# A change to a kernel

A Trainium2 kernel in raw Bass. Each change is traced through the code before it is run; then its result is given, and at the end why.

## The inputs

From the reference program:

~~~python
kernel_name = 'mk_seq_preln_d1_jaxref_r8_bb622b'
_drawn_inputs = setup_inputs
def setup_inputs(seed: int=0):
    np.random.seed(seed)
    _w = jnp.asarray
    def _L0_attn_setup():
        import jax, jax.numpy as jnp
        import numpy as np
        B, S, D, H = (4, 256, 128, 16)
        HD = D // H
        LN_EPS = 1e-05
        KERN_EPS = 1e-06
        def kernel_func(q, k):
            scores = jnp.einsum('bhqd,bhkd->bhqk', q, k) / jnp.sqrt(jnp.asarray(HD, q.dtype))
            w = jax.nn.relu(scores)
            return w / (jnp.sum(w, axis=-1, keepdims=True) + KERN_EPS)
        key = jax.random.key(seed)
        k1, k2, k3 = jax.random.split(key, 3)
        scale = 1.0 / np.sqrt(D)
        return {'x': jax.random.normal(k1, (B, S, D), dtype=jnp.float32), 'w_qkv': jax.random.normal(k2, (D, 3 * D), dtype=jnp.float32) * scale, 'w_out': jax.random.normal(k3, (D, D), dtype=jnp.float32) * scale, 'b_out': jnp.zeros((D,), dtype=jnp.float32), 'gamma': jnp.ones((D,), dtype=jnp.float32), 'beta': jnp.zeros((D,), dtype=jnp.float32)}
    _L0_attn_in = _L0_attn_setup()
    def _L0_ffn_setup():
        import jax, jax.numpy as jnp
        import numpy as np
        INPUT_SIZE = 128
        OUTPUT_SIZE = 128
        key = jax.random.key(seed)
        kx, kt, kp, ktn, kpn = jax.random.split(key, 5)
        x = jax.random.normal(kx, (8, 256, INPUT_SIZE), dtype=jnp.float32)
        theta = jax.random.normal(kt, (INPUT_SIZE, OUTPUT_SIZE), dtype=jnp.float32) * 0.02
        phi = jax.random.normal(kp, (INPUT_SIZE, OUTPUT_SIZE), dtype=jnp.float32) * 0.02
        theta_noise = jax.random.normal(ktn, (INPUT_SIZE, OUTPUT_SIZE), dtype=jnp.float32) * 0.01
        phi_noise = jax.random.normal(kpn, (INPUT_SIZE, OUTPUT_SIZE), dtype=jnp.float32) * 0.01
        return {'x': x, 'theta': theta, 'phi': phi, 'theta_noise': theta_noise, 'phi_noise': phi_noise}
    _L0_ffn_in = _L0_ffn_setup()
    _d = {'L0_attn_x': _L0_attn_in['x'], 'L0_attn_w_qkv': _L0_attn_in['w_qkv'], 'L0_attn_w_out': _L0_attn_in['w_out'], 'L0_attn_b_out': _L0_attn_in['b_out'], 'L0_attn_gamma': _L0_attn_in['gamma'], 'L0_attn_beta': _L0_attn_in['beta'], 'L0_ffn_theta': _L0_ffn_in['theta'], 'L0_ffn_phi': _L0_ffn_in['phi'], 'L0_ffn_theta_noise': _L0_ffn_in['theta_noise'], 'L0_ffn_phi_noise': _L0_ffn_in['phi_noise']}
    _x0 = _d['L0_attn_x']
    _d['L0_attn_x'] = jax.random.normal(jax.random.fold_in(jax.random.key(seed), 1), (1, 2048, 128), dtype=_x0.dtype)
    del _x0
    return _d
def setup_inputs(seed=0):
    import zlib
    import numpy as np
    out = dict(_drawn_inputs(seed))
    spreads = {'L0_attn_b_out': (0.0, 0.1), 'L0_attn_gamma': (1.0, 0.2), 'L0_attn_beta': (0.0, 0.1)}
    factors = {'L0_ffn_theta': 8.0, 'L0_ffn_theta_noise': 8.0}
    for name, (base, spread) in spreads.items():
        noise = np.random.default_rng([zlib.crc32(name.encode()), seed]).standard_normal(out[name].shape)
        drawn = base * np.exp(spread * noise) if base else spread * noise
        out[name] = jnp.asarray(drawn.astype(out[name].dtype))
    for name, factor in factors.items():
        out[name] = (out[name] * factor).astype(out[name].dtype)
    return out
~~~

## The kernel

This version passes the check below. Parts that the changes do not touch are left out, as marked.

~~~python
import math
from contextlib import ExitStack
import concourse.bass as bass
from concourse import mybir
F32 = mybir.dt.float32
F32R = mybir.dt.float32r
ALU = mybir.AluOpType
ACT = mybir.ActivationFunctionType
P = 128
S, D, H = 2048, 128, 16
HD = D // H
NT = S // P
TPC = 4
NC = NT // TPC
CW = TPC * P
G = 4
HPG = H // G
VW = 32
STEPS = G * NT
W_STEPS = 4
WARM_UP = 9
PSUM_PAIRS = 3
LAG = 2
FIRST_BOTH_LATE = ((4, 11, 13, 15), (3, 8, 10, 12, 14), (3, 5, 8, 10), (5, 8, 11, 13))
DVE_BOTH_LATE = ((), (), (12,), (3,))
BOTH_LATE = ((3, 7, 11, 13, 15), (3, 5, 7, 9, 11, 15), (3, 7, 11, 15), (3, 7, 11, 15))
LN_EPS = 1e-5
DEN_EPS = 1e-6 * math.sqrt(HD)
TWO_PI = 2 * math.pi
ROUND = 1.5 * 2.0**23
TWO_PI_PARTS = (6.28125, 0.0019340515136718750, TWO_PI - 6.28125 - 0.0019340515136718750)
PI_BELOW = 3.1415925
NORM_SEQ = 2
POST_SEQ = 7
class Own:
    def __init__(self, engine, sem, base=0):
        self.engine, self.sem, self.base, self.n = engine, sem, base, 0
    def later(self, instruction):
        self.n += 1
        instruction.then_inc(self.sem, 1)
    def wait(self):
        self.engine.wait_ge(self.sem, self.base + self.n)
    def __call__(self, instruction):
        self.later(instruction)
        self.wait()
def block_kernel(nc, x, w_qkv, w_out, b_out, gamma, beta, theta, phi, theta_noise, phi_noise, out):
# ... lines 47 to 49 left out
    with ctx:
        def sb(name, shape, dt=F32):
            return ctx.enter_context(nc.sbuf_tensor(name, shape, dt))
        def sem(name):
            return ctx.enter_context(nc.semaphore(name))
# ... lines 55 to 61 left out
        k_head = sb("k_head", [P, CW], F32R)
        q_head = sb("q_head", [P, CW], F32R)
        low_rows = sb("low_rows", [P, 2])
# ... lines 65 to 72 left out
        k_rep = sb("k_rep", [P, G, S], F32R)
        q_rep = sb("q_rep", [P, G, CW], F32R)
# ... lines 75 to 82 left out
        pv_dram = nc.dram_tensor("pv_dram", [G, HPG, VW, CW], F32).ap()
        inverse_dram = nc.dram_tensor("inverse_dram", [H, CW], F32).ap()
# ... lines 85 to 110 left out
        eps_dram = nc.dram_tensor("eps_dram", [NT, P], F32).ap()
# ... lines 112 to 117 left out
        sc = [ctx.enter_context(nc.psum_tensor(f"sc{i}", [P, 2, CW], F32)) for i in range(PSUM_PAIRS)]
        pv = [ctx.enter_context(nc.psum_tensor(f"pv{i}", [P, CW], F32)) for i in range(2)]
# ... lines 120 to 125 left out
        w_rep_ready = sem("w_rep_ready")
# ... lines 127 to 134 left out
        rep_done = sem("rep_done")
        k_head_ready = sem("k_head_ready")
        q_head_ready = sem("q_head_ready")
        rep_ready = sem("rep_ready")
# ... lines 139 to 143 left out
        w3_ready = sem("w3_ready")
# ... lines 145 to 216 left out
        def k_turn(c):
            return (4, 1, 2, 3)[c]
        def chunk(c):
            return bass.ds(c * TPC, TPC)
        class Part:
            def __init__(self, j, half=None):
                self.j, self.half = j, half
                self.n = j if half is None else j + half
                self.lo, self.tiles = (0, TPC) if half is None else (2 * half, 2)
                self.own = (post_own[half or 0], POST_SEQ * (0 if half else j))
                if half is None:
                    self.o_bank = self.y_bank = pv[1]
                    self.x1_bank = pv[0]
                else:
                    self.pv_bank, self.o_bank = sc[half][:, 0, :], sc[half][:, 1, :]
                    self.y_bank = sc[2][:, half, :]
                    self.x1_bank = self.pv_bank
            def sl(self):
                return slice(self.lo, self.lo + self.tiles)
            def cols(self):
                return slice(self.lo * P, (self.lo + self.tiles) * P)
            def all(self):
                return range(self.lo, self.lo + self.tiles)
            def rows(self):
                return bass.ds(self.j * TPC + self.lo, self.tiles)
            def pieces(self):
                if self.half is None:
                    return [(2 * self.j + i, range(2 * i, 2 * i + 2), pv[1]) for i in range(2)]
                return [(2 * (self.j + self.half) + i, range(self.lo + i, self.lo + i + 1), bank)
                        for i, bank in enumerate((self.o_bank, self.y_bank))]
        def pair_bank(c, s, late):
            return (2 * (STEPS * c + s) + late) % PSUM_PAIRS
        def act_takes_both(c, s):
            return s % NT in (BOTH_LATE if c else FIRST_BOTH_LATE)[s // NT]
        def dve_takes_both(c, s):
            return c == 0 and s % NT in DVE_BOTH_LATE[s // NT]
        def row(v, d):
            return v[:, :].unsqueeze(1).to_broadcast([P, d, D])
        with nc.Block() as block:
            @block.sync
            def _(sp):
                def replicate_q(c, g):
                    for j in range(4):
                        src = q_lo if j % 2 else q_hi
                        sp.dma_start(
                            q_rep[j:P:4, g, :].bitcast(F32),
                            src[32 * g:32 * g + 32, bass.ds(c * CW, CW)].bitcast(F32),
                        ).then_inc(q_loaded[g], 16)
                def replicate_k(g, lo, n, done, parts=range(4)):
                    for j in parts:
                        src = k_lo if j // 2 else k_hi
                        sp.dma_start(
                            k_rep[j:P:4, g, lo:lo + n].bitcast(F32),
                            src[32 * g:32 * g + 32, lo:lo + n].bitcast(F32),
                        ).then_inc(done, 16)
                def store(part):
                    sp.wait_ge(x2_ready, part.n + 1 if part.half is None else part.j + 2 * part.half + 2)
                    sp.dma_start(out_v[:, part.rows(), :], x2[:, part.sl(), :]).then_inc(stored, 16)
                def save_values(c, g):
                    m = G * c + g
                    sp.wait_ge(pv_out, m + 1)
                    if g == 0 and c > 0:
                        sp.wait_ge(raw_loaded, 16 * c)
                        sp.wait_ge(sums_loaded, 16 * c)
                    sp.dma_start(pv_dram[g].rearrange("i v q -> (i v) q"), pv_sb[:, :]).then_inc(pv_saved, 16)
                def scale_values(c, groups):
# ... lines 283 to 294 left out
                    sp.dma_start(o_scale[0:HD * heads, :], inverse_dram[0:heads].unsqueeze(1).to_broadcast(
                        [heads, HD, CW])).then_inc(scale_loaded, 16)
                def next_queries(c, g):
                    if c == 0:
                        sp.wait_ge(q_lo_ready, c + 2)
                    for s in scores:
                        sp.wait_ge(s, STEPS * c + NT * (g + 1))
                    replicate_q(c + 1, g)
# ... lines 303 to 345 left out
            def _(pool):
# ... lines 347 to 354 left out
                def pad_v(g):
                    heads = slice(HPG * g, HPG * (g + 1))
                    nc.gpsimd.memset(v_sb[:, :, heads, HD + 1:VW], 0.0).then_inc(v_pad, 1)
                pad_v(0)
                def means(c):
                    return mv[:, chunk(c), 0:1].to_broadcast([P, TPC, D])
                def normalise_x(c):
                    pool.wait_ge(rstd_ready, c + 1)
                    nc.gpsimd.tensor_tensor(xn[:, chunk(c), :], x_sb[:, chunk(c), :],
                                            means(c), ALU.subtract).then_inc(centred, 1)
                    pool.wait_ge(centred, c + 1)
                    nc.gpsimd.tensor_tensor(xn[:, chunk(c), :], xn[:, chunk(c), :],
                                            rstd[:, chunk(c)].unsqueeze(2).to_broadcast([P, TPC, D]),
                                            ALU.mult).then_inc(xn_ready, 1)
                pool.wait_ge(q_lo_ready, 1)
                pool.wait_ge(var_ready, NC)
                for g in range(1, G):
                    pad_v(g)
                pool.wait_ge(rstd_ready, NC)
                nc.gpsimd.tensor_tensor(eps_std[:, :], var_eps[:, :], rstd[:, :], ALU.mult).then_inc(std_ready, 1)
                pool.wait_ge(std_ready, 1)
                nc.gpsimd.tensor_scalar(eps_std[:, :], eps_std[:, :], DEN_EPS, None,
                                        ALU.mult).then_inc(eps_std_ready, 1)
                pool.wait_ge(eps_std_ready, 1)
                pool.wait_ge(angles_ready, 1)
# ... lines 380 to 387 left out
                for c in range(NC):
                    if c < NC - 1:
                        nc.gpsimd.tensor_tensor(xn[:, chunk(c), :], xn[:, chunk(c), :], row(bout_b, TPC),
                                                ALU.add).then_inc(xb_ready, 1)
                    pool.wait_ge(x_centred, c + 1)
                    nc.gpsimd.tensor_tensor(x_sb[:, chunk(c), :], x_sb[:, chunk(c), :], row(beta_b, TPC),
                                            ALU.add).then_inc(xb_ready, 1)
                def scale_o(c, groups):
                    rows = slice(0, HPG * HD * groups)
                    pool.wait_ge(raw_loaded, 16 * (c + 1))
                    pool.wait_ge(scale_loaded, 16 * (c + 1))
                    if c > 0:
                        pool.wait_ge(proj_done, c)
                    nc.gpsimd.tensor_tensor(oT[rows, :], o_raw[rows, :], o_scale[rows, :],
                                            ALU.mult).then_inc(oT_ready if groups == G else oT_three, 1)
                def mean_again(part):
                    pool.wait_ge(x1_ready, part.n + 1)
                    nc.gpsimd.tensor_tensor(x2[:, part.sl(), :], x1[:, part.sl(), :],
                                            mv[:, part.rows(), 0:1].to_broadcast([P, part.tiles, D]),
                                            ALU.add).then_inc(mean_back, 1)
                def finish(part):
                    mean_again(part)
                    for n, tiles, _ in part.pieces():
                        sl = slice(tiles.start, tiles.stop)
                        pool.wait_ge(sq_ready, n + 1)
                        nc.gpsimd.tensor_tensor(mag[:, sl, :], sq[:, sl, 0, :], sq[:, sl, 1, :],
                                                ALU.add).then_inc(sum_ready, 1)
                    pool.wait_ge(mag_ready, 2 * part.n + 2)
                    pool.wait_ge(mean_back, part.n + 1)
                    nc.gpsimd.tensor_tensor(x2[:, :, :], x2[:, :, :], mag[:, :, :], ALU.add).then_inc(x2_ready, 1)
                def centred_tail():
                    last = chunk(NC - 1)
# ... lines 420 to 425 left out
                    nc.gpsimd.tensor_tensor(wout_tail[:, 1, :], wout_tail[:, 0, :], gamma_b[:, :],
                                            ALU.mult).then_inc(tail_ready, 1)
                    pool.wait_ge(bias_centred, 1)
                    nc.gpsimd.tensor_tensor(x_tail[:, 0, :, :], xn[:, last, :], row(bias_tail, TPC),
                                            ALU.add).then_inc(x_tail_centred, 1)
                    pool.wait_ge(x_tail_centred, 1)
                    nc.gpsimd.tensor_tensor(x_tail[:, 1, :, :], x_tail[:, 0, :, :], row(gamma_b, TPC),
                                            ALU.mult).then_inc(tail_ready, 1)
                nc.gpsimd.memset(eps_col[:, :], LN_EPS).then_inc(eps_ready, 1)
                scale_o(0, G)
# ... lines 436 to 448 left out
            def _(act):
                def root(c):
                    act.wait_ge(var_ready, c + 1)
                    nc.scalar.activation(rstd[:, chunk(c)], inv_var[:, chunk(c)], ACT.Sqrt).then_inc(rstd_ready, 1)
                def take_xT(c):
                    act.wait_ge(xT_done, c + 2)
                    nc.scalar.copy(xT[:, c * CW:(c + 1) * CW], xT_bank[c]).then_inc(xT_ready, 1)
                def take_k(c):
                    act.wait_ge(k_done, k_turn(c))
                    nc.scalar.copy(k_hi[:, c * CW:(c + 1) * CW], k_bank[c]).then_inc(k_hi_ready, 1)
                def take_q(c):
                    act.wait_ge(q_done, c + 1)
                    nc.scalar.copy(q_hi[:, c * CW:(c + 1) * CW], q_bank[c]).then_inc(q_hi_ready, 1)
                def take_v(c):
                    act.wait_ge(v_done, c + 1)
                    act.wait_ge(var_ready, c + 1)
                    nc.scalar.activation(v_sb[:, chunk(c), :, HD],
                                         inv_var[:, chunk(c)].unsqueeze(2).to_broadcast([P, TPC, H]), ACT.Sqrt)
                    for t in range(TPC):
                        n = c * TPC + t
                        last = nc.scalar.activation(v_sb[:, n, :, 0:HD],
                                                    v_bank[c][:, t * P:(t + 1) * P].rearrange("p (h d) -> p h d", h=H),
                                                    ACT.Copy, scale=inv_var[:, n:n + 1])
                    last.then_inc(v_ready, 1)
                def take_head(head, bank, n, ready):
                    act.wait_ge(rep_done, n + 1)
                    nc.scalar.copy(head[:, :], bank).then_inc(ready, 1)
                act.dma_start(x_sb[:, 2:TPC, :], x_v[:, 2:TPC, :]).then_inc(x_second, 16)
                act.wait_ge(ident_ready, 1)
                nc.scalar.activation(spare_act[:, :], ident[:, 0:1], ACT.Sqrt)
                for half in range(2):
                    act.wait_ge(xT_done, half + 1)
                    cols = slice(half * 2 * P, (half + 1) * 2 * P)
                    nc.scalar.copy(xT[:, cols], xT_bank[0][:, half, 0:2 * P]).then_inc(xT_ready, 1)
                take_xT(1)
                take_head(k_head, sc[1][:, 0, :], 0, k_head_ready)
                take_head(q_head, pv[0][:, :], 1, q_head_ready)
                take_v(0)
                def relu_step(c, s):
                    early, late = sc[pair_bank(c, s, 0)], sc[pair_bank(c, s, 1)]
                    act.wait_ge(scores[0], STEPS * c + s + 1)
                    none = dve_takes_both(c, s)
                    nc.scalar.activation(w_buf[:, s % W_STEPS, 0, :], early[:, 0, :],
                                         ACT.Relu).then_inc(relu[0], 2 if none else 1)
                    if none:
                        return
                    act.wait_ge(scores[1], STEPS * c + s + 1)
                    n = 2 if act_takes_both(c, s) else 1
                    nc.scalar.activation(w_buf[:, s % W_STEPS, 2:2 + n, :], late[:, 0:n, :],
                                         ACT.Relu).then_inc(relu[0], 1)
                def take_pv(m, bank):
                    act.wait_ge(pv_done, m + 1)
                    act.wait_ge(pv_saved, 16 * m)
                    nc.scalar.copy(pv_sb[:, :], bank[:, :]).then_inc(pv_out, 1)
                def trig():
                    act.wait_ge(angles_ready, 1)
                    nc.scalar.activation(ffn_w[:, :, :], angles[:, 0:2, :], ACT.Sin).then_inc(trig_done, 1)
                def sine_table():
                    act.wait_ge(angles_ready, 1)
                    nc.scalar.activation(spare_act[:, :], angles[:, 0, 0:1], ACT.Sin)
                def sqrt_table():
                    nc.scalar.activation(spare_act[:, :], rstd[:, 0:1], ACT.Sqrt)
                def take_oT(part):
                    last = slice((G - 1) * HPG * HD, P)
                    act.wait_ge(oT_done, part.half + 1)
                    nc.scalar.copy(oT[last, part.cols()],
                                   part.o_bank[last, 0:part.tiles * P]).then_inc(oT_ready, 1)
                def post_root(part):
                    act.wait_ge(iv_ready[0], part.n + 1)
                    nc.scalar.activation(rs_p[:, part.sl()], iv_p[:, 0, part.sl()], ACT.Sqrt).then_inc(rs_ready, 1)
                def take_x1T(part):
                    act.wait_ge(x1T_done, part.n + 1)
                    nc.scalar.copy(x1T[:, part.cols()], part.x1_bank[:, 0:part.tiles * P]).then_inc(x1T_ready, 1)
                def square(part, i):
                    n, tiles, bank = part.pieces()[i]
                    act.wait_ge(ffn_done, n + 1)
                    nc.scalar.activation(sq[:, tiles.start:tiles.stop, :, :].rearrange("p t c d -> p (t c d)"),
                                         bank[:, 0:len(tiles) * 2 * D], ACT.Square).then_inc(sq_ready, 1)
                def magnitude(part, i):
                    n, tiles, _ = part.pieces()[i]
                    if i == 0:
                        act.wait_ge(iv_ready[1], part.n + 1)
                    act.wait_ge(sum_ready, n + 1)
                    for t in tiles:
                        last = nc.scalar.activation(mag[:, t, :], mag[:, t, :], ACT.Sqrt, scale=iv_p[:, 1, t:t + 1])
                    last.then_inc(mag_ready, 1)
                def after_pass(j):
                    part = Part(j)
                    return [((1, 4), lambda: post_root(part)), ((1, 13), lambda: take_x1T(part)),
                            ((2, 5), lambda: square(part, 0)), ((2, 9), lambda: square(part, 1)),
                            ((2, 13), lambda: magnitude(part, 0)), ((3, 5), lambda: magnitude(part, 1))]
                def run_pass(c, hooks):
                    for g in range(G):
                        for k in range(NT):
                            relu_step(c, NT * g + k)
                            if k == 1 and not c == g == 0:
                                take_pv(G * c + g - 1, pv[(g + 1) % 2])
                            for at, hook in hooks:
                                if at == (g, k):
                                    hook()
# ... lines 549 to 561 left out
                for part in halves:
                    nc.scalar.copy(pv_sb[:, part.cols()], pv[1][:, part.cols()]).then_inc(pv_out, 1)
                def tail_root(part):
                    act.wait_ge(tail_var, part.half + 1)
                    nc.scalar.activation(std_p[:, part.sl()], mv_p[:, part.sl(), 1], ACT.Sqrt,
                                         bias=eps_col[:, :]).then_inc(tail_std, 1)
# ... lines 568 to 576 left out
            def _(dve):
# ... lines 578 to 585 left out
                rows(nc.vector.tensor_scalar_mul(low_rows[:, :], low_rows[:, :], -1.0))
                def statistics(c):
                    dve.wait_ge(x_loaded[c], 16)
                    for t in range(c * TPC, (c + 1) * TPC):
                        if t == 2:
                            dve.wait_ge(x_second, 16)
                        last = nc.vector.bn_stats(stats[:, t, :], x_sb[:, t, :])
                    last.then_inc(stats_own, 1)
                def variance(c):
                    dve.wait_ge(stats_own, c + 1)
                    for t in range(c * TPC, (c + 1) * TPC):
                        last = nc.vector.bn_aggr(mv[:, t, :], stats[:, t, :])
                    own(last)
                    own(nc.vector.tensor_scalar_add(var_eps[:, chunk(c)], mv[:, chunk(c), 1], LN_EPS))
                    nc.vector.reciprocal(inv_var[:, chunk(c)], var_eps[:, chunk(c)]).then_inc(var_ready, 1)
                def low_part(lo, hi, hi_ready, lo_ready, c, bank, turn):
                    cols = slice(c * CW, (c + 1) * CW)
                    dve.wait_ge(hi_ready, turn)
                    nc.vector.tensor_tensor(lo[:, cols], bank, hi[:, cols].bitcast(F32),
                                            ALU.subtract).then_inc(lo_ready, 1)
                def take_k(c):
                    low_part(k_lo, k_hi, k_hi_ready, k_lo_ready, c, k_bank[c], k_turn(c))
                def take_q(c):
                    low_part(q_lo, q_hi, q_hi_ready, q_lo_ready, c, q_bank[c], c + 1)
                def low_rows_of(out, head, bank, n, ready):
                    dve.wait_ge(ready, 1)
                    nc.vector.scalar_tensor_tensor(out=out, in0=head[:, :].bitcast(F32), scalar=low_rows[:, n:n + 1],
                                                   in1=bank, op0=ALU.mult, op1=ALU.add).then_inc(rep_ready, 1)
                def take_weights():
                    centred_w = sc[2][:, 1, 0:3 * D].rearrange("p (h c d) -> p c h d", h=H, c=3)
                    dve.wait_ge(w_centred, 1)
                    for n in (1, 0):
                        nc.vector.tensor_copy(w_rep[:, n, :].rearrange("p (h d j) -> p h d j", h=HPG, j=4),
                                              centred_w[:, n, 0:HPG].unsqueeze(3).to_broadcast([P, HPG, HD, 4])
                                              ).then_inc(w_rep_ready, 1)
                    nc.vector.tensor_copy(w3[:, :, :].rearrange("p c (h d) -> p c h d", h=H),
                                          centred_w).then_inc(w3_ready, 1)
                statistics(0)
                take_weights()
                statistics(1)
                variance(0)
                low_rows_of(k_rep[:, 0, 0:CW], k_head, sc[1][:, 0, :], 1, k_head_ready)
                low_rows_of(q_rep[:, 0, :], q_head, pv[0][:, :], 0, q_head_ready)
                variance(1)
                def relu_step(c, s):
                    early, late = sc[pair_bank(c, s, 0)], sc[pair_bank(c, s, 1)]
                    both = act_takes_both(c, s)
                    dve.wait_ge(scores[0], STEPS * c + s + 1)
                    nc.vector.tensor_scalar(w_buf[:, s % W_STEPS, 1, :], early[:, 1, :],
                                            0.0, None, ALU.max).then_inc(relu[1], 2 if both else 1)
                    if not both:
                        dve.wait_ge(scores[1], STEPS * c + s + 1)
                        n = 0 if dve_takes_both(c, s) else 1
                        nc.vector.tensor_scalar(w_buf[:, s % W_STEPS, 2 + n:4, :], late[:, n:2, :],
                                                0.0, None, ALU.max).then_inc(relu[1], 1)
                def normalise(half, bank, tiles):
                    own = Own(dve, norm_own, NORM_SEQ * half)
                    n = tiles.stop - tiles.start
# ... lines 644 to 651 left out
                    nc.vector.tensor_tensor(
                        o_sb[:, tiles, (G - 1) * HPG * HD:].rearrange("p t (i d) -> p t i d", i=HPG),
                        pvT[:, :, :, 0:HD], den[:, tiles, :].unsqueeze(3).to_broadcast([P, n, HPG, HD]),
                        ALU.mult).then_inc(normed, 1)
                def invert_sums(c, groups):
                    rows = slice(0, HPG * HD * groups)
                    own = Own(dve, inverse_own, c)
                    dve.wait_ge(sums_loaded, 16 * (c + 1))
                    if c > 0:
                        dve.wait_ge(inverse_saved, 16 * c)
                    dve.wait_ge(eps_loaded, 16 * NC)
                    own(nc.vector.tensor_tensor(sums[rows, :], sums[rows, :], eps_spread[rows, c, :], ALU.add))
                    nc.vector.reciprocal(inverse[rows, :], sums[rows, :]).then_inc(inverse_ready, 1)
                def trig_angles(own):
                    both = angles[:, 0:2, :]
                    def add_noise():
                        dve.wait_ge(angles_loaded, 64)
                        own(nc.vector.tensor_tensor(both, both, angles[:, 2:4, :], ALU.add))
                    def in_turns():
                        nc.vector.tensor_scalar(turns[:, 0, :], angles[:, 0, :], 1 / TWO_PI, 0.25, ALU.mult, ALU.add)
                        own(nc.vector.tensor_scalar(turns[:, 1, :], angles[:, 1, :], 1 / TWO_PI, None, ALU.mult))
                    def whole_turns():
                        own(nc.vector.tensor_scalar_add(turns[:, :, :], turns[:, :, :], ROUND))
                        own(nc.vector.tensor_scalar_add(turns[:, :, :], turns[:, :, :], -ROUND))
                    def subtract(part):
                        own(nc.vector.scalar_tensor_tensor(out=both, in0=turns[:, :, :], scalar=-part, in1=both,
                                                           op0=ALU.mult, op1=ALU.add))
                    def clamp():
                        own(nc.vector.tensor_scalar_add(angles[:, 0, :], angles[:, 0, :], math.pi / 2))
                        nc.vector.tensor_scalar(both, both, PI_BELOW, -PI_BELOW, ALU.min,
                                                ALU.max).then_inc(angles_ready, 1)
                    return [add_noise, in_turns, whole_turns,
                            *(lambda part=part: subtract(part) for part in TWO_PI_PARTS), clamp]
                def residual(part):
                    dve.wait_ge(proj_done, part.n + 1)
                    nc.vector.tensor_tensor(
                        y[:, part.sl(), :],
                        part.y_bank[:, 0:part.tiles * P].rearrange("p (t d) -> p t d", t=part.tiles),
                        xn[:, part.rows(), :], ALU.add).then_inc(y_ready, 1)
                    dve.wait_ge(y_ready, part.n + 1)
                def post_stats(part, src):
                    for t in part.all():
                        last = nc.vector.bn_stats(stats_p[:, t, :], src[:, t, :])
                    part.chain(last)
                def post_inverse(part, norm):
                    nc.vector.memset(spare[:, :], 0.0)
                    for t in part.all():
                        last = nc.vector.bn_aggr(mv_p[:, t, :], stats_p[:, t, :])
                    part.chain(last)
                    part.chain(nc.vector.tensor_scalar_add(iv_p[:, norm, part.sl()], mv_p[:, part.sl(), 1], LN_EPS))
                    nc.vector.reciprocal(iv_p[:, norm, part.sl()],
                                         iv_p[:, norm, part.sl()]).then_inc(iv_ready[norm], 1)
                def times_gamma(part):
                    for t in part.all():
                        last = nc.vector.scalar_tensor_tensor(out=y[:, t, :], in0=y[:, t, :], scalar=mv_p[:, t, 0:1],
                                                              in1=gamma_b[:, :], op0=ALU.subtract, op1=ALU.mult)
                    part.chain.later(last)
                def first_residual(part):
                    dve.wait_ge(rs_ready, part.n + 1)
                    part.chain.wait()
                    for t in part.all():
                        last = nc.vector.scalar_tensor_tensor(
                            out=x1[:, t, :], in0=y[:, t, :], scalar=rs_p[:, t:t + 1],
                            in1=x_sb[:, bass.ds(part.j * TPC + t, 1), :].rearrange("p o d -> p (o d)"),
                            op0=ALU.mult, op1=ALU.add)
                    last.then_inc(x1_ready, 1)
                    dve.wait_ge(x1_ready, part.n + 1)
                def centre_ffn_w():
                    dve.wait_ge(means_done, 1)
                    nc.vector.tensor_copy(eps_T[:, :], pv[0][0:NT, 2 * D:2 * D + P]).then_inc(eps_T_ready, 1)
                    both = ffn_w[:, :, :].rearrange("p c d -> p (c d)")
                    nc.vector.tensor_tensor(both, both, pv[0][:, 0:2 * D], ALU.subtract).then_inc(ffn_w_ready, 1)
                def start_chain(part):
                    part.chain = Own(dve, *part.own)
                    return part
                def after_pass(j):
                    part = start_chain(Part(j))
                    return [((0, 7), lambda: invert_sums(j, G)),
                            ((0, 13), lambda: residual(part)), ((0, 15), lambda: post_stats(part, y)),
                            ((1, 3), lambda: post_inverse(part, 0)), ((1, 5), lambda: times_gamma(part)),
                            ((1, 7), lambda: first_residual(part)), ((1, 9), lambda: post_stats(part, x1)),
                            ((1, 11), lambda: post_inverse(part, 1)),
                            ((3, 15), lambda: dve.wait_ge(x2_ready, part.n + 1))]
                def run_pass(c, hooks):
                    for g in range(G):
                        for k in range(NT):
                            relu_step(c, NT * g + k)
                            for at, hook in hooks:
                                if at == (g, k):
                                    hook()
                trig = Own(dve, trig_own)
                run_pass(0, [((0, 0), lambda: take_k(1)), ((0, 1), lambda: statistics(2)),
                             ((0, 2), lambda: variance(2)), ((0, 4), lambda: statistics(3)),
                             ((0, 8), lambda: variance(3)),
                             ((0, 3), lambda: take_k(2)), ((0, 5), lambda: take_k(3)),
                             ((0, 6), lambda: take_k(0)), ((0, 7), lambda: take_q(0)),
                             ((1, 8), lambda: take_q(1)), ((2, 8), lambda: take_q(2)),
                             ((3, 8), lambda: take_q(3)), ((3, 13), centre_ffn_w)]
                         + list(zip(((1, 10), (1, 12), (1, 14), (2, 3), (2, 5), (2, 7), (2, 10)),
                                    trig_angles(trig))))
                dve.wait_ge(xb_ready, 2 * NC - 1)
                dve.wait_ge(consts_loaded, 64)
                def tail_means():
                    own = Own(dve, means_own)
                    nc.vector.tensor_reduce(row_means[:, 0:1], wout_sb[:, :], mybir.AxisListType.X, ALU.add)
                    own(nc.vector.tensor_reduce(row_means[:, 1:2], bout_b[:, :], mybir.AxisListType.X, ALU.add))
                    nc.vector.tensor_scalar_mul(row_means[:, :], row_means[:, :], 1 / D).then_inc(means_ready, 1)
# ... lines 759 to 763 left out
                def tail_stats(part):
                    dve.wait_ge(proj_done, part.n + 1)
                    for n, t in enumerate(part.all()):
                        last = nc.vector.bn_stats(stats_p[:, t, :], part.y_bank[:, n * P:(n + 1) * P])
                    own[part.half](last)
                def tail_variance(part):
                    for t in part.all():
                        last = nc.vector.bn_aggr(mv_p[:, t, :], stats_p[:, t, :])
                    last.then_inc(tail_var, 1)
                def tail_inverse(part):
                    dve.wait_ge(tail_std, part.half + 1)
                    own[part.half].later(nc.vector.reciprocal(rs_p[:, part.sl()], std_p[:, part.sl()]))
                def tail_x1(part):
                    dve.wait_ge(scaled_done, part.half + 1)
                    own[part.half].wait()
                    for n, t in enumerate(part.all()):
                        last = nc.vector.scalar_tensor_tensor(
                            out=x1[:, t, :], in0=pv[part.half][:, n * P:(n + 1) * P], scalar=rs_p[:, t:t + 1],
                            in1=x_sb[:, bass.ds(part.j * TPC + t, 1), :].rearrange("p o d -> p (o d)"),
                            op0=ALU.mult, op1=ALU.add)
                    last.then_inc(x1_ready, 1)
                    dve.wait_ge(x1_ready, part.n + 1)
                def tail_sum(part, i):
                    n, (t,), _ = part.pieces()[i]
                    dve.wait_ge(sq_ready, n + 1)
                    nc.vector.tensor_tensor(mag[:, t, :], sq[:, t, 0, :], sq[:, t, 1, :],
                                            ALU.add).then_inc(sum_ready, 1)
                def tail_finish(part, i):
                    n, (t,), _ = part.pieces()[i]
                    if i == 0:
                        dve.wait_ge(mean_back, part.n + 1)
                    dve.wait_ge(mag_ready, n + 1)
                    nc.vector.tensor_tensor(x2[:, t, :], x2[:, t, :], mag[:, t, :], ALU.add).then_inc(x2_ready, 1)
                for part in halves:
                    normalise(part.half, part.pv_bank, part.sl())
# ... lines 799 to 813 left out
                        stage(part, 0)
                        stage(part, 1)
            @block.tensor
            def _(pe):
                def transpose_first():
                    for t in range(TPC):
                        if t % 2 == 0:
                            pe.wait_ge(x_second if t else x_loaded[0], 16)
                        last = nc.tensor.transpose(xT_bank[0][:, t // 2, t % 2 * P:(t % 2 + 1) * P], x_sb[:, t, :], ident[:, :])
                        if t % 2:
                            last.then_inc(xT_done, 1)
                def project_rep(n, bank):
                    pe.wait_ge(w_rep_ready, 2 - n)
                    nc.tensor.matmul(bank, w_rep[:, n, :], xT[:, 0:CW], start=True,
                                     stop=True).then_inc(rep_done, 1)
                def transpose_x(c):
                    pe.wait_ge(x_loaded[c], 16)
                    if c == 2:
                        pe.wait_ge(xT_ready, 3)
                    elif c == 3:
                        pe.wait_ge(k_hi_ready, k_turn(2))
                        pe.wait_ge(k_lo_ready, k_turn(2))
                    for t in range(TPC):
                        last = nc.tensor.transpose(xT_bank[c][:, t * P:(t + 1) * P], x_sb[:, c * TPC + t, :],
                                                   ident[:, :])
                    last.then_inc(xT_done, 1)
                def project_k(c):
                    pe.wait_ge(xT_ready, c + 2)
                    if c == 2:
                        pe.wait_ge(v_ready, 2)
                    elif c == 0:
                        pe.wait_ge(k_hi_ready, k_turn(3))
                        pe.wait_ge(k_lo_ready, k_turn(3))
                    nc.tensor.matmul(k_bank[c], w3[:, 1, :], xT[:, c * CW:(c + 1) * CW], start=True,
                                     stop=True).then_inc(k_done, 1)
                def project_q(c):
                    if c > 0:
                        pe.wait_ge(pv_out, c)
                    else:
                        pe.wait_ge(k_hi_ready, NC)
                        pe.wait_ge(k_lo_ready, NC)
                    nc.tensor.matmul(q_bank[c], w3[:, 0, :], xT[:, c * CW:(c + 1) * CW], start=True,
                                     stop=True).then_inc(q_done, 1)
                def project_v(c):
                    if c == 1:
                        pe.wait_ge(xT_ready, 4)
                    elif c == 2:
                        pe.wait_ge(q_hi_ready, 1)
                        pe.wait_ge(q_lo_ready, 1)
                    elif c == 3:
                        pe.wait_ge(v_ready, 3)
                    for t in range(TPC):
                        last = nc.tensor.matmul(v_bank[c][:, t * P:(t + 1) * P],
                                                xT[:, (c * TPC + t) * P:(c * TPC + t + 1) * P], w3[:, 2, :],
                                                start=True, stop=True)
                    last.then_inc(v_done, 1)
                def warm_up(n, bank):
                    for _ in range(n):
                        nc.tensor.matmul(bank[:, 0:P], ident[:, :], ident[:, :], start=True, stop=True)
                pe.wait_ge(ident_ready, 1)
                warm_up(WARM_UP, pv[0])
                transpose_first()
                pe.wait_ge(centring_ready, 1)
                pe.wait_ge(wqkv_loaded, 16)
                nc.tensor.matmul(sc[2][:, 1, 0:3 * D], x1T[:, 0:P], wqkv_sb[:, :], start=True,
                                 stop=True).then_inc(w_centred, 1)
                transpose_x(1)
                pe.wait_ge(xT_ready, 2)
                project_rep(1, sc[1][:, 0, :])
                project_rep(0, pv[0][:, :])
                pe.wait_ge(w3_ready, 1)
                project_v(0)
                def score_step(c, s):
                    g, k = divmod(s, NT)
                    first = c == 0
                    if k == 0:
                        if first and g == 0:
                            pe.wait_ge(rep_ready, 2)
                        else:
                            pe.wait_ge(q_loaded[g], 64 * (c + 1) - (64 if g == 0 else 0))
                    if first and g == 0 and k % TPC == 0 and k > 0:
                        pe.wait_ge(k0_loaded[k // TPC], 64)
                    if first and g > 0 and k == 0:
                        pe.wait_ge(k_loaded[g], 64)
                    for half in range(2):
                        buf = pair_bank(c, s, half)
                        pair = 2 * (STEPS * c + s) + half
                        if pair >= PSUM_PAIRS:
                            for r in relu:
                                pe.wait_ge(r, pair - PSUM_PAIRS + 1)
                        elif buf == 0:
                            pe.wait_ge(xT_ready, 2)
                        elif buf == 1:
                            pe.wait_ge(rep_ready, 1)
                        else:
                            pe.wait_ge(v_ready, 1)
                        for i in (2 * half, 2 * half + 1):
                            rows = slice(32 * i, 32 * i + 32)
                            last = nc.tensor.matmul(sc[buf][:, i % 2, :], k_rep[rows, g, k * P:(k + 1) * P],
                                                    q_rep[rows, g, :], start=True, stop=True)
                        last.then_inc(scores[half], 1)
                def value_step(c, s):
                    g, k = divmod(s, NT)
                    first = c == 0
                    bank = pv[g % 2]
                    for r in relu:
                        pe.wait_ge(r, 2 * (STEPS * c + s) + 2)
# ... lines 921 to 945 left out
                    if k == NT - 1:
                        last.then_inc(pv_done, 1)
                def transpose_tiles(bank, src, tiles, done):
                    for n, t in enumerate(tiles):
                        last = nc.tensor.transpose(bank[:, n * P:(n + 1) * P], src(t), ident[:, :])
                    last.then_inc(done, 1)
                def transpose_pv(half, bank, tiles):
                    pe.wait_ge(pv_out, G * NC + half)
                    transpose_tiles(bank, lambda t: pv_sb[:, t * P:(t + 1) * P], tiles, pvT_done)
                def transpose_o(part):
                    pe.wait_ge(o_zero, 1)
                    pe.wait_ge(normed, part.half + 1)
                    transpose_tiles(part.o_bank, lambda t: o_sb[:, t, :], part.all(), oT_done)
                def project_out(part):
                    pe.wait_ge(oT_ready, part.n + 1)
                    if part.half is None:
                        pe.wait_ge(pv_out, G * (part.j + 1))
                    else:
                        pe.wait_ge(oT_three, 1)
                    for n, t in enumerate(part.all()):
                        last = nc.tensor.matmul(part.y_bank[:, n * P:(n + 1) * P], oT[:, t * P:(t + 1) * P],
                                                wout_sb[:, :], start=True, stop=True)
                    last.then_inc(proj_done, 1)
                def transpose_x1(part):
                    pe.wait_ge(x1_ready, part.n + 1)
                    if part.half is None:
                        pe.wait_ge(pv_out, G * part.j + G + 1)
                    transpose_tiles(part.x1_bank, lambda t: x1[:, t, :], part.all(), x1T_done)
                def ffn_means():
                    pe.wait_ge(averager_ready, 1)
                    pe.wait_ge(trig_done, 1)
                    pe.wait_ge(q_hi_ready, NC)
                    pe.wait_ge(q_lo_ready, NC)
                    nc.tensor.matmul(pv[0][:, 0:2 * D], averager[:, :], ffn_w[:, :, :].rearrange("p c d -> p (c d)"),
                                     start=True, stop=True)
                    pe.wait_ge(eps_std_ready, 1)
                    nc.tensor.transpose(pv[0][0:NT, 2 * D:2 * D + P], eps_std[:, :],
                                        ident[:, :]).then_inc(means_done, 1)
# ... lines 984 to 995 left out
                def after_pass(j):
                    part = Part(j)
                    return [((0, 12), lambda: project_out(part)),
                            ((1, 11), lambda: transpose_x1(part)), ((2, 4), lambda: ffn(part, 0)),
                            ((2, 8), lambda: ffn(part, 1))]
                def run_pass(c, hooks):
                    for s in range(STEPS):
                        score_step(c, s)
                        if s < LAG and c > 0:
                            value_step(c - 1, STEPS - LAG + s)
                        if s == 0:
                            if c == 0:
                                project_k(1)
                            continue
                        g, k = divmod(s - 1, NT)
                        for at, hook in hooks:
                            if at == (g, k):
                                hook()
                        if s >= LAG:
                            value_step(c, s - LAG)
# ... lines 1016 to 1028 left out
                first, second = halves
                def tail_x(part, which, bank):
                    nc.tensor.matmul(bank[:, 0:part.tiles * P], ident[:, :],
                                     x_tail[:, which, part.sl(), :].rearrange("p t d -> p (t d)"),
                                     start=True, stop=False)
                def project_tail(part, which, bank, done):
                    if which == 0:
                        pe.wait_ge(oT_ready, part.n + 1)
                        pe.wait_ge(oT_three, 1)
                    for n, t in enumerate(part.all()):
                        last = nc.tensor.matmul(bank[:, n * P:(n + 1) * P], oT[:, t * P:(t + 1) * P],
                                                wout_tail[:, which, :], start=False, stop=n == part.tiles - 1)
                    last.then_inc(done, 1)
# ... lines 1042 to 1059 left out
_INS = ["x", "w_qkv", "w_out", "b_out", "gamma", "beta", "theta", "phi", "theta_noise", "phi_noise"]
def kernel(**inputs):
# ... lines 1062 to 1066 left out
    for name in _INS:
# ... lines 1068 to 1070 left out
        args.append(nc.dram_tensor(f"{name}_dram", a.shape, mybir.dt.from_np(a.dtype), kind="ExternalInput").ap())
    args.append(nc.dram_tensor("out_dram", (1, S, D), F32, kind="ExternalOutput").ap())
# ... lines 1073 to 1076 left out
~~~

## The check

Each version is built for the chip and then run in the instruction-level simulator with its race detector on. The run must end, and the outputs must be finite and agree with the reference within bounds. A version can fail by a data race, a semaphore race, a deadlock, NaN or inf, wrong values, a read of memory that it has not written, or a refusal by the build. The simulator fills memory that was never written with NaN and refuses most reads of bytes that still belong to an earlier tile.

## Change 1, to the kernel above

~~~diff
--- before.py
+++ after.py
@@ -18,7 +18,7 @@
 VW = 32
 STEPS = G * NT
 W_STEPS = 4
-WARM_UP = 9
+WARM_UP = 7
 PSUM_PAIRS = 3
 LAG = 2
 FIRST_BOTH_LATE = ((4, 11, 13, 15), (3, 8, 10, 12, 14), (3, 5, 8, 10), (5, 8, 11, 13))
@@ -470,9 +470,9 @@
                                                     v_bank[c][:, t * P:(t + 1) * P].rearrange("p (h d) -> p h d", h=H),
                                                     ACT.Copy, scale=inv_var[:, n:n + 1])
                     last.then_inc(v_ready, 1)
-                def take_head(head, bank, n, ready):
+                def take_head(head, bank, n, ready, cols):
                     act.wait_ge(rep_done, n + 1)
-                    nc.scalar.copy(head[:, :], bank).then_inc(ready, 1)
+                    nc.scalar.copy(head[:, cols], bank[:, cols]).then_inc(ready, 1)
                 act.dma_start(x_sb[:, 2:TPC, :], x_v[:, 2:TPC, :]).then_inc(x_second, 16)
                 act.wait_ge(ident_ready, 1)
                 nc.scalar.activation(spare_act[:, :], ident[:, 0:1], ACT.Sqrt)
@@ -481,8 +481,8 @@
                     cols = slice(half * 2 * P, (half + 1) * 2 * P)
                     nc.scalar.copy(xT[:, cols], xT_bank[0][:, half, 0:2 * P]).then_inc(xT_ready, 1)
                 take_xT(1)
-                take_head(k_head, sc[1][:, 0, :], 0, k_head_ready)
-                take_head(q_head, pv[0][:, :], 1, q_head_ready)
+                take_head(q_head, pv[0][:, :], 0, q_head_ready, slice(0, CW))
+                take_head(k_head, sc[2][:, 1, :], 1, k_head_ready, slice(0, CW))
                 take_v(0)
                 def relu_step(c, s):
                     early, late = sc[pair_bank(c, s, 0)], sc[pair_bank(c, s, 1)]
@@ -607,14 +607,14 @@
                     low_part(k_lo, k_hi, k_hi_ready, k_lo_ready, c, k_bank[c], k_turn(c))
                 def take_q(c):
                     low_part(q_lo, q_hi, q_hi_ready, q_lo_ready, c, q_bank[c], c + 1)
-                def low_rows_of(out, head, bank, n, ready):
+                def low_rows_of(out, head, bank, n, ready, cols):
                     dve.wait_ge(ready, 1)
-                    nc.vector.scalar_tensor_tensor(out=out, in0=head[:, :].bitcast(F32), scalar=low_rows[:, n:n + 1],
-                                                   in1=bank, op0=ALU.mult, op1=ALU.add).then_inc(rep_ready, 1)
+                    nc.vector.scalar_tensor_tensor(out=out[:, cols], in0=head[:, cols].bitcast(F32),
+                                                   scalar=low_rows[:, n:n + 1], in1=bank[:, cols], op0=ALU.mult, op1=ALU.add).then_inc(rep_ready, 1)
                 def take_weights():
                     centred_w = sc[2][:, 1, 0:3 * D].rearrange("p (h c d) -> p c h d", h=H, c=3)
                     dve.wait_ge(w_centred, 1)
-                    for n in (1, 0):
+                    for n in range(2):
                         nc.vector.tensor_copy(w_rep[:, n, :].rearrange("p (h d j) -> p h d j", h=HPG, j=4),
                                               centred_w[:, n, 0:HPG].unsqueeze(3).to_broadcast([P, HPG, HD, 4])
                                               ).then_inc(w_rep_ready, 1)
@@ -624,9 +624,9 @@
                 take_weights()
                 statistics(1)
                 variance(0)
-                low_rows_of(k_rep[:, 0, 0:CW], k_head, sc[1][:, 0, :], 1, k_head_ready)
-                low_rows_of(q_rep[:, 0, :], q_head, pv[0][:, :], 0, q_head_ready)
-                variance(1)
+                low_rows_of(q_rep[:, 0, :], q_head, pv[0][:, :], 0, q_head_ready, slice(0, CW))
+                low_rows_of(k_rep[:, 0, 0:CW], k_head, sc[2][:, 1, :], 1, k_head_ready, slice(0, P))
+                low_rows_of(k_rep[:, 0, 0:CW], k_head, sc[2][:, 1, :], 1, k_head_ready, slice(P, CW))
                 def relu_step(c, s):
                     early, late = sc[pair_bank(c, s, 0)], sc[pair_bank(c, s, 1)]
                     both = act_takes_both(c, s)
@@ -740,9 +740,9 @@
                                 if at == (g, k):
                                     hook()
                 trig = Own(dve, trig_own)
-                run_pass(0, [((0, 0), lambda: take_k(1)), ((0, 1), lambda: statistics(2)),
-                             ((0, 2), lambda: variance(2)), ((0, 4), lambda: statistics(3)),
-                             ((0, 8), lambda: variance(3)),
+                run_pass(0, [((0, 0), lambda: take_k(1)), ((0, 1), lambda: variance(1)),
+                             ((0, 2), lambda: statistics(2)), ((0, 4), lambda: variance(2)),
+                             ((0, 8), lambda: statistics(3)), ((0, 9), lambda: variance(3)),
                              ((0, 3), lambda: take_k(2)), ((0, 5), lambda: take_k(3)),
                              ((0, 6), lambda: take_k(0)), ((0, 7), lambda: take_q(0)),
                              ((1, 8), lambda: take_q(1)), ((2, 8), lambda: take_q(2)),
@@ -823,7 +823,7 @@
                         if t % 2:
                             last.then_inc(xT_done, 1)
                 def project_rep(n, bank):
-                    pe.wait_ge(w_rep_ready, 2 - n)
+                    pe.wait_ge(w_rep_ready, n + 1)
                     nc.tensor.matmul(bank, w_rep[:, n, :], xT[:, 0:CW], start=True,
                                      stop=True).then_inc(rep_done, 1)
                 def transpose_x(c):
@@ -879,8 +879,9 @@
                                  stop=True).then_inc(w_centred, 1)
                 transpose_x(1)
                 pe.wait_ge(xT_ready, 2)
-                project_rep(1, sc[1][:, 0, :])
                 project_rep(0, pv[0][:, :])
+                pe.wait_ge(w3_ready, 1)
+                project_rep(1, sc[2][:, 1, :])
                 pe.wait_ge(w3_ready, 1)
                 project_v(0)
                 def score_step(c, s):
@@ -891,6 +892,8 @@
                             pe.wait_ge(rep_ready, 2)
                         else:
                             pe.wait_ge(q_loaded[g], 64 * (c + 1) - (64 if g == 0 else 0))
+                    if first and g == 0 and k == 1:
+                        pe.wait_ge(rep_ready, 3)
                     if first and g == 0 and k % TPC == 0 and k > 0:
                         pe.wait_ge(k0_loaded[k // TPC], 64)
                     if first and g > 0 and k == 0:
@@ -903,9 +906,8 @@
                                 pe.wait_ge(r, pair - PSUM_PAIRS + 1)
                         elif buf == 0:
                             pe.wait_ge(xT_ready, 2)
-                        elif buf == 1:
-                            pe.wait_ge(rep_ready, 1)
-                        else:
+                        elif buf == 2:
+                            pe.wait_ge(rep_ready, 3)
                             pe.wait_ge(v_ready, 1)
                         for i in (2 * half, 2 * half + 1):
                             rows = slice(32 * i, 32 * i + 32)
~~~

### Trace

1. The diff, hunk by hunk.
- `WARM_UP` 9 to 7: fewer identity matmuls into `pv[0][:, 0:P]`.
- `take_head` gains `cols`; touches `k_head`, `q_head`, `rep_done`.
- ScalarE order becomes q first (`pv[0]`, n=0), then k from `sc[2][:, 1, :]` (n=1), all 512 columns.
- `low_rows_of` gains `cols`; `take_weights` writes `w_rep` in the order n = 0, 1.
- VectorE prologue: q, k columns 0:128, k columns 128:512; `rep_ready` gets three increments; `variance(1)` leaves the prologue.
- VectorE hooks: `variance(1)` at (0,1), `statistics(2)` (0,2), `variance(2)` (0,4), `statistics(3)` (0,8), `variance(3)` (0,9).
- `project_rep` waits `w_rep_ready >= n + 1`.
- TensorE: q projection, `w3_ready` wait, k projection into `sc[2][:, 1, :]`.
- `score_step`: `rep_ready >= 3` at k == 1.
- Pair waits: the buf 1 wait is removed; buf 2 waits `rep_ready >= 3` and `v_ready >= 1`.

2. `w_rep_ready` and `rep_done`. The copies run n=0 (value 1), n=1 (value 2). `project_rep(0)` waits 1 and `project_rep(1)` waits 2, each matching its slice. `rep_done` 1 is the q matmul and 2 the k matmul; `take_head` waits n + 1 = 1 for q and 2 for k. The pairings agree.

3. Does the k projection overwrite the centred weights too early? `centred_w = sc[2][:, 1, 0:3 * D]` is read by three VectorE copies. `project_rep(1, sc[2][:, 1, :])` follows `w3_ready >= 1` (last copy) and `w_rep_ready >= 2` (both others). Every reader has signalled. The matmul has `start=True` and writes 512 fp32, one full bank, so no stale column survives.

4. ScalarE and VectorE on the same bank. `low_rows_of` for k waits `k_head_ready >= 1`, raised by the ScalarE copy out of `sc[2][:, 1, :]`; the second call repeats that wait, already met. For q, `q_head_ready` does likewise for `pv[0]`. The two k calls write disjoint columns, 0:128 and 128:512, with one PSUM input each; `out[:, cols]` slices an access pattern of 512 columns.

5. `rep_ready` against the score reads. The increments come from one engine: 1 = q, 2 = k 0:128, 3 = k 128:512. Step s=0 reads `q_rep[rows, 0, :]` and `k_rep[rows, 0, 0:128]` after `rep_ready >= 2`. Step s=1 reads columns 128:256 after the new wait for 3; s=2 and s=3 read 256:512 later in the same stream. From k=4 the `k0_loaded` waits take over unchanged.

6. Score banks. Pair 0 is `sc[0]`, pair 1 `sc[1]`, pair 2 (s=1, half 0) `sc[2]`, pair 3 `sc[0]` under the relu waits. Pair 2, i=1 overwrites `sc[2][:, 1, :]`, last read by the third `low_rows_of`; `rep_ready >= 3` stands before it, and the ScalarE read precedes that call through `k_head_ready`. This reuse is closed.

7. The removed buf 1 wait. It guarded the k data in `sc[1][:, 0, :]`, which has moved. Did it also guard a transposed x bank? The definitions of `xT_bank`, `v_bank` and `k_bank` are left out. `xT_bank[0]` is indexed `[:, half, ...]`, a whole pair, read by the two copies that give `xT_ready` 1 and 2, which TensorE waits for. `xT_bank[1]` is read by `take_xT(1)`, which precedes both `take_head` calls in the strict FIFO ScalarE queue. Pair 1 follows `rep_ready >= 2`, hence `k_head_ready`, hence a copy two instructions behind `take_xT(1)`. The old guard `rep_ready >= 1` was a chain of this form through `k_head_ready`, and `rep_ready >= 2` at k == 0 still contains it.

8. Could `xT_bank[1]` be `sc[2][:, 1, :]`? `transpose_x(1)` is issued directly after the matmul that writes the centred weights there, with only `x_loaded` as a wait, so it would destroy them; it is another bank. If it is `pv[0]`, the q projection would need `take_xT(1)` done. Before, `project_rep(0, pv[0])` followed only `xT_ready >= 2` and `w_rep_ready`, neither implying `xT_ready >= 3`, so that placement is excluded by the passing version.

9. `project_v(0)` now sits next to the k projection. `v_bank[0]` cannot be `sc[2][:, 1, :]` harmlessly: it would overwrite k while ScalarE reads it. The wait `v_ready >= 1` for buf 2 places `v_bank[0]` in `sc[2]`, and the `w3_ready` wait before `project_v(0)` is explained already by its operand `w3[:, 2, :]`. So either half of `sc[2]` fits the old waits, and the defining line is left out. In half 0, it is a separate 2 KiB bank from the k data and nothing collides. The printed lines show no overlap.

10. The warm-up. Seven matmuls into `pv[0][:, 0:P]` carry no semaphore, and the q projection overwrites the bank with `start=True` on the same engine, where the Trainium skill, "PSUM — Partial Sum Buffer", states that matmuls complete in program order.

11. Moved statistics. `variance(c)` waits `stats_own >= c + 1`. Order: `statistics(1)` in the prologue, `variance(1)` at k=1, `statistics(2)` k=2, `variance(2)` k=4, `statistics(3)` k=8, `variance(3)` k=9. Each wait follows its increment, and `var_ready` still rises 1, 2, 3, 4 by chunk.

12. Can the later `var_ready` close a cycle? ScalarE's `take_v(c)` and `root(c)` wait `var_ready >= c + 1`. `var_ready` 2 moves from the prologue to after VectorE's `relu_step` s=1 and `take_k(1)`; value 3 from k=2 to k=4, behind `take_k(2)` at k=3; value 4 from k=8 to k=9. VectorE's s=1 needs scores of pairs 2 and 3, hence `v_ready >= 1` and both relu counts at 1. `take_k(2)` needs `project_k(2)`, which waits `v_ready >= 2`, hence `take_v(1)`, hence `var_ready >= 2`. That arrives after s=1, before VectorE's k=3 hook, provided ScalarE places `take_v(1)` after its relu of pair 2's predecessors and after `take_k(1)`. `take_v(2)` needs `project_v(2)`, which waits `q_lo_ready >= 1` from the hook at (0,7), later than `variance(2)`. `take_v(3)` follows `v_ready >= 3`; it blocks only if it stands before a ScalarE relu that the s=9 scores need, that is pair 16 or lower. The hook lists of ScalarE and TensorE and part of `value_step` are left out, so the positions cannot be checked. `root(c)` has the same dependence on unseen positions.

13. GpSimd waits `var_ready >= NC` before `pad_v(g)` for g of 1 and above, needed from group 1 at s=16; `variance(3)` at s=9 does not depend on that.

14. Weighing. No printed line leads to a fault. The riskiest new access is the k projection into `sc[2][:, 1, :]`, closed on entry by `pe.wait_ge(w3_ready, 1)` and on exit by `pe.wait_ge(rep_ready, 3)`. Open possibilities, in order: a deadlock from the later `var_ready` against unseen hooks, then a bank overlap with `v_bank[0]`. Both rest on omitted lines. The forecast is that this version passes.

Verdict before the run: it passes the check (chance of passing: 72 in 100).

### Result

The version passed the check. It also gave the right result on a Trainium2 chip.

## Why change 1 passed

A near version failed with a data race:

~~~text
PsumBankConflict: PSUM bank conflict (core 0): DVE READ(sc2) and the earlier Activation READ(sc2) both use PSUM bank 5, partitions 0-31, and nothing orders them: the earlier instruction is Activation instruction #8 and engine DVE is only synchronized with Activation instructions through #7.
Prior Instruction I-406 : ACT TensorCopy wait:S[rep_done]>=2 out=[dt.float32r@k_head_set+128:[[512, 128], [1, 384]]] in=[dt.float32@sc2_set+640:[[1024, 128], [1, 384]]]  update:S[k_head_ready]++1
[cut]
~~~

From that version to this one:

~~~diff
--- before.py
+++ after.py
@@ -483,6 +483,5 @@
                 take_xT(1)
                 take_head(q_head, pv[0][:, :], 0, q_head_ready, slice(0, CW))
-                take_head(k_head, sc[2][:, 1, :], 1, k_head_ready, slice(0, P))
-                take_head(k_head, sc[2][:, 1, :], 1, k_head_ready, slice(P, CW))
+                take_head(k_head, sc[2][:, 1, :], 1, k_head_ready, slice(0, CW))
                 take_v(0)
                 def relu_step(c, s):
@@ -609,6 +608,6 @@
                 def take_q(c):
                     low_part(q_lo, q_hi, q_hi_ready, q_lo_ready, c, q_bank[c], c + 1)
-                def low_rows_of(out, head, bank, n, ready, cols, turn=1):
-                    dve.wait_ge(ready, turn)
+                def low_rows_of(out, head, bank, n, ready, cols):
+                    dve.wait_ge(ready, 1)
                     nc.vector.scalar_tensor_tensor(out=out[:, cols], in0=head[:, cols].bitcast(F32),
                                                    scalar=low_rows[:, n:n + 1], in1=bank[:, cols], op0=ALU.mult, op1=ALU.add).then_inc(rep_ready, 1)
@@ -628,5 +627,5 @@
                 low_rows_of(q_rep[:, 0, :], q_head, pv[0][:, :], 0, q_head_ready, slice(0, CW))
                 low_rows_of(k_rep[:, 0, 0:CW], k_head, sc[2][:, 1, :], 1, k_head_ready, slice(0, P))
-                low_rows_of(k_rep[:, 0, 0:CW], k_head, sc[2][:, 1, :], 1, k_head_ready, slice(P, CW), 2)
+                low_rows_of(k_rep[:, 0, 0:CW], k_head, sc[2][:, 1, :], 1, k_head_ready, slice(P, CW))
                 def relu_step(c, s):
                     early, late = sc[pair_bank(c, s, 0)], sc[pair_bank(c, s, 1)]
~~~

The weakest place is the bank behind `sc[2][:, 1, :]`, which ScalarE and VectorE both read once the k projection has landed there. The deciding rule comes from the Trainium skill, "PSUM — Partial Sum Buffer": two engines must not access one bank and quadrant at once, even if both only read, and even at disjoint columns. The message applies the same rule.

In this version ScalarE empties the bank in one copy, `take_head(k_head, sc[2][:, 1, :], 1, k_head_ready, slice(0, CW))`. Therefore `dve.wait_ge(ready, 1)` in `low_rows_of` places both VectorE reads after the whole ScalarE read.

The near version split that copy into `slice(0, P)` and `slice(P, CW)`. Its message names I-406, which reads `sc2_set+640` for 384 columns. That is the second copy: 512 + 128 = 640 and 512 − 128 = 384. The VectorE partner is likely the `slice(0, P)` call. It waited for `k_head_ready` to reach 1, which the first copy had already raised, while the other call waited for 2. Its data dependence was met, but nothing ordered it after ScalarE's second read of bank 5. The near version on a chip was not run.

The bank's writers are held by `pe.wait_ge(w3_ready, 1)` before `project_rep(1, ...)` and by `pe.wait_ge(rep_ready, 3)` before pair 2.

The trace in hindsight. Step 4 decided it, by tying VectorE's `k_head_ready >= 1` wait to the ScalarE copy out of `sc[2][:, 1, :]`. It did not state that this holds because that copy is the bank's single ScalarE read at that point, nor the read-against-read rule. Steps 3 and 6 closed the writes. Steps 7, 8 and 9 reasoned from the printed waits about where `xT_bank` and `v_bank[0]` lie, because their definitions are left out. Steps 12 and 13 rested on left-out hook lists and `value_step`. The pass settles both open doubts for this version: the later `var_ready` closes no cycle, and the detector found no conflict between `v_bank[0]` and the k data.

To carry over. When a PSUM evacuation is split by columns so that a second engine can start early, check that the second engine's first read of the bank waits for the first engine's last access to that bank and quadrant. Disjoint columns and read-only access do not remove the conflict.
